# A change to a kernel

A Trainium2 kernel in raw Bass. Each change is traced through the code before it is run; then its result is given, and at the end why.

## The inputs

From the reference program:

~~~python
kernel_name = 'mk_perceiver_d4_seqx_r4_54b6b7'
~~~

The reference program's inputs, by name, type and shape:

~~~text
x: float32 [1, 128, 256]
ctx_1024: float32 [1, 12544, 256]
_lenS2: int32 [1]
mask_1x1xSxS2_if1: int32 [1, 1, 128, 12544]
L0_xattn_Wq: float32 [256, 256]
L0_xattn_Wk: float32 [256, 256]
L0_xattn_Wv: float32 [256, 256]
L0_xattn_gru_wi: float32 [768, 256]
L0_xattn_gru_wh: float32 [768, 256]
L0_xattn_gru_bi: float32 [768]
L0_xattn_gru_bh: float32 [768]
L0_xattn_slot_norm_w: float32 [256]
L0_xattn_input_norm_w: float32 [256]
L0_attn_qK: float32 [256, 256]
L0_attn_qV: float32 [256, 256]
L0_attn_kK: float32 [256, 256]
L0_attn_kV: float32 [256, 256]
L0_attn_vK: float32 [256, 256]
L0_attn_vV: float32 [256, 256]
L0_attn_pK: float32 [256, 256]
L0_attn_pV: float32 [256, 256]
L0_attn_fK: float32 [1024, 256]
L0_attn_fV: float32 [1024, 256]
L0_ffn_w_gate: float32 [768, 256]
L0_ffn_w_up: float32 [768, 256]
L0_ffn_w_down: float32 [256, 768]
L1_xattn_W: float32 [256, 256]
L1_xattn_b: float32 [256]
L1_attn_Wqkv: float32 [768, 256]
L1_attn_bqkv: float32 [768]
L1_attn_Wo: float32 [256, 256]
L1_attn_bo: float32 [256]
L1_ffn_Wg: float32 [256, 16]
L1_ffn_w1: float32 [16, 256, 1024]
L1_ffn_w2: float32 [16, 1024, 256]
L2_xattn_w_q: float32 [256, 256]
L2_xattn_w_k: float32 [256, 256]
L2_xattn_w_v: float32 [256, 256]
L2_xattn_w_o: float32 [256, 256]
L2_attn_Wq: float32 [256, 256]
L2_attn_Wk: float32 [256, 256]
L2_attn_Wv: float32 [256, 256]
L2_attn_Wb: float32 [256, 4]
L2_attn_conv_w_q: float32 [256, 4]
L2_attn_conv_w_k: float32 [256, 4]
L2_attn_conv_w_v: float32 [256, 4]
L2_attn_fir_short_w: float32 [4, 64, 5]
L2_attn_fir_long_w: float32 [4, 64, 64]
L2_attn_mlp_w1: float32 [272, 256]
L2_attn_mlp_b1: float32 [256]
L2_attn_mlp_w2: float32 [256, 4]
L2_attn_mlp_b2: float32 [4]
L2_attn_logit_temp: float32 [1]
L2_attn_conv_res_logit: float32 [4]
L2_attn_rms_w: float32 [64]
L2_attn_Wo: float32 [256, 256]
L2_ffn_wqkv: float32 [2, 256, 1536]
L2_ffn_q_scale: float32 [2, 64]
L2_ffn_k_scale: float32 [2, 64]
L2_ffn_wo: float32 [2, 512, 256]
L2_ffn_ln_g: float32 [2, 256]
L2_ffn_ln_b: float32 [2, 256]
L2_ffn_w1: float32 [2, 256, 1364]
L2_ffn_b1: float32 [2, 1364]
L2_ffn_w2: float32 [2, 682, 256]
L2_ffn_b2: float32 [2, 256]
L3_attn_Wq: float32 [256, 1024]
L3_attn_bq: float32 [1024]
L3_attn_Wkv: float32 [256, 256]
L3_attn_bkv: float32 [256]
L3_attn_Wo: float32 [1024, 256]
L3_ffn_t_emb: float32 [4, 256]
L3_ffn_sw1: float32 [256, 512]
L3_ffn_sb1: float32 [512]
L3_ffn_sw3: float32 [256, 512]
L3_ffn_sb3: float32 [512]
L3_ffn_sw2: float32 [512, 256]
L3_ffn_sb2: float32 [256]
L3_ffn_w1: float32 [8, 256, 256]
L3_ffn_b1: float32 [8, 256]
L3_ffn_w2: float32 [8, 256, 256]
L3_ffn_b2: float32 [8, 256]
~~~

## The kernel

This version passes the check below. Parts that the changes do not touch are left out, as marked.

~~~python
from contextlib import ExitStack
import numpy as np
import concourse.bass as bass
from concourse import mybir
ALU = mybir.AluOpType
ACT = mybir.ActivationFunctionType
F32 = mybir.dt.float32
BF16 = mybir.dt.bfloat16
I32 = mybir.dt.int32
X_AXIS = mybir.AxisListType.X
PSUM_BANK = 512
P = 128
D = 256
DC = D // P
CTX = 12544
TILE = 7
GROUP = TILE * P
GROUPS = CTX // GROUP
# ... lines 19 to 24 left out
class Stage:
# ... lines 26 to 30 left out
    def sb(self, name, shape, dt=F32):
        return self.mem.enter_context(self.nc.sbuf_tensor(f"{self.name}_{name}", shape, dt))
    def psum(self, name, banks=1):
        return self.mem.enter_context(self.nc.psum_tensor(f"{self.name}_{name}", [P, banks * PSUM_BANK], F32))
    def pack(self, dram, spec):
        buf = self.sb("weights", [P, sum(n for _, n in spec)])
        at, parts = 0, {}
        for name, n in spec:
            parts[name] = buf[:, at:at + n]
            at += n
# ... lines 41 to 52 left out
    def link(ins):
        count[0] += 1
        ins.then_inc(sem, 1)
        eng.wait_ge(sem, count[0])
    return link
def await_count(eng, sem, count):
    if not (isinstance(count, int) and count <= 0):
# ... lines 60 to 62 left out
def spread(ap, n):
    return ap.unsqueeze(2).to_broadcast([ap.shape[0], ap.shape[1], n])
def repeat(ap, n):
    return ap.unsqueeze(1).to_broadcast([ap.shape[0], n, ap.shape[1]])
def product(pe, out, pairs):
    for i, (lhs, rhs) in enumerate(pairs):
        last = pe.matmul(out, lhs, rhs, start=i == 0, stop=i == len(pairs) - 1)
    return last
def transposes(pe, out, src, ident, n):
    for c in range(n):
        last = pe.transpose(out[:, c, :], src[:, c * P:(c + 1) * P], ident)
    return last
def norm_buffers(st, tag):
    return st.sb(f"{tag}_stats", [P, 6]), st.sb(f"{tag}_mv", [P, 4])
def norm_vector(dve, link, st, tag, x, out, bufs, eps=LN_EPS):
# ... lines 78 to 82 left out
    link(dve.reciprocal(mv[:, 2:3], mv[:, 3:4]))
# ... lines 84 to 88 left out
def softmax_vector(dve, link, st, tag, src, e, small, scale, mask=None):
    heads, n = e.shape[1], e.shape[2]
    if mask is not None:
        link(dve.scalar_tensor_tensor(out=e, in0=src, scalar=scale, in1=repeat(mask, heads),
                                      op0=ALU.mult, op1=ALU.add))
        src = e
    link(dve.tensor_reduce(small[:, 0, :], src, X_AXIS, ALU.max))
    dve.tensor_tensor(e, src, spread(small[:, 0, :], n), ALU.subtract).then_inc(st(f"{tag}_shifted"), 1)
    dve.wait_ge(st(f"{tag}_exp"), 1)
    link(dve.tensor_reduce(small[:, 1, :], e, X_AXIS, ALU.add))
    link(dve.reciprocal(small[:, 0, :], small[:, 1, :]))
    dve.tensor_tensor(e, e, spread(small[:, 0, :], n), ALU.mult).then_inc(st(f"{tag}_probs"), 1)
    dve.wait_ge(st(f"{tag}_probs"), 1)
def softmax_scalar(act, st, tag, e, scale):
    act.wait_ge(st(f"{tag}_shifted"), 1)
    act.activation(e, e, ACT.Exp, scale=scale).then_inc(st(f"{tag}_exp"), 1)
def residual_vector(dve, st, x, add, ready):
    dve.wait_ge(st(ready), 1)
    dve.tensor_tensor(x, x, add, ALU.add).then_inc(st("residual"), 1)
    dve.wait_ge(st("residual"), 1)
SLOT_SPEC = [("wq", DC * D), ("wk", DC * D), ("wv", DC * D), ("wi", DC * 3 * D), ("wh", DC * 3 * D),
# ... lines 110 to 115 stand in the diff
        square = st.sb("square", [P, 2 * HALF, D])
        square_d = st.sb("square_d", [P, TILE - TILE // 2, D])
        ms = st.sb("ms", [P, GROUPS * TILE])
        rows = T["ctx_rows"]
        with nc.Block() as block:
            @block.sync
            def _(sp):
                def load(i, b, first=False):
                    group, tile = (i * 2 + b, i * (2 * TILE) + b * TILE) if first else \
                        (sp.snap(i * 2 + b), sp.snap(i * (2 * TILE) + b * TILE))
                    if not first:
                        sp.wait_ge(st(f"rows_in{b}"), i * 16)
                    sp.dma_start(K.ctx[:, bass.ds(tile, TILE), 0:D],
                                 rows[bass.ds(group, 1)].rearrange("o p t d -> p (o t) d")
                                 ).then_inc(st(f"rows_in{b}"), 16)
                load(0, 0, first=True)
                load(0, 1, first=True)
                with sp.Fori(1, GROUPS // 2) as i:
                    load(i, 0)
                    load(i, 1)
            @block.scalar
            def _(act):
                def squares(i, b, first=False):
# ... lines 139 to 141 left out
                    for t in range(HALF):
                        tile = i * (2 * TILE) + b * TILE + t
                        act.activation(square[:, b * HALF + t:b * HALF + t + 1, :], K.ctx[:, bass.ds(tile, 1), 0:D], ACT.Square,
                                       accum_out=ms[:, bass.ds(tile, 1)]).then_inc(st("ms_s"), 1)
                squares(0, 0, first=True)
                squares(0, 1, first=True)
                with act.Fori(1, GROUPS // 2) as i:
# ... lines 149 to 151 left out
                act.activation(K.ctx[:, :, D], ms[:, :], ACT.Sqrt).then_inc(st("rms"), 1)
            @block.vector
            def _(dve):
                def squares(i, b, first=False):
                    dve.wait_ge(st(f"rows_in{b}"), i * 16 + 16)
                    some = bass.ds(i * (2 * TILE) + b * TILE + HALF, TILE - HALF)
                    if not first:
                        dve.wait_ge(st("ms_d"), i * 2 + b)
                    dve.tensor_tensor(square_d[:, :], K.ctx[:, some, 0:D], K.ctx[:, some, 0:D], ALU.mult).then_inc(st("squared"), 1)
                    dve.wait_ge(st("squared"), i * 2 + b + 1)
                    dve.tensor_reduce(ms[:, some], square_d[:, :], X_AXIS, ALU.add).then_inc(st("ms_d"), 1)
                squares(0, 0, first=True)
                squares(0, 1)
                with dve.Fori(1, GROUPS // 2) as i:
                    squares(i, 0)
                    squares(i, 1)
                dve.wait_ge(st("ms_s"), GROUPS * HALF)
                dve.wait_ge(st("ms_d"), GROUPS)
                link = linked(dve, st("ms_mean"))
                link(dve.tensor_scalar(ms[:, :], ms[:, :], 1.0 / D, SLOT_EPS, ALU.mult, ALU.add))
                dve.wait_ge(st("rms"), 1)
                dve.reciprocal(K.rinv[:, :], K.ctx[:, :, D]).then_inc(st("rinv"), 1)
                dve.wait_ge(st("rinv"), 1)
def stage_slots(nc, K, T):
    with Stage(nc, "slots") as st:
        wbuf, W = st.pack(nc, SLOT_SPEC)
# ... lines 178 to 184 stand in the diff
        normedT = st.sb("normedT", [P, DC, P])
        qT = st.sb("qT", [P, DC, P])
        qkT = st.sb("qkT", [P, DC, P])
        pooled = st.sb("pooled", [P, D + 1])
        pooledT = st.sb("pooledT", [P, DC, P])
        updT = st.sb("updT", [P, DC, P])
        gate = st.sb("gate", [P, 2 * D])
# ... lines 192 to 294 stand in the diff
                    act.activation(cand[:, :], cand[:, :], ACT.Tanh).then_inc(st("cand"), 1)
            @block.vector
            def _(dve):
# ... lines 298 to 303 stand in the diff
                    dve.tensor_scalar(small[:, 1:2], small[:, 0:1], 1.0 / D, SLOT_EPS, ALU.mult, ALU.add).then_inc(st("ms"), 1)
                    dve.wait_ge(st("rms"), it + 1)
# ... lines 306 to 367 stand in the diff
                    link(dve.tensor_tensor(hcand[:, :], hcand[:, :], gate[:, 0:D], ALU.mult))
                    dve.tensor_tensor(cand[:, :], cand[:, :], hcand[:, :], ALU.add).then_inc(st("cand_in"), 1)
                    dve.wait_ge(st("cand"), it + 1)
                    link(dve.tensor_tensor(hcand[:, :], slots[:, :], cand[:, :], ALU.subtract))
                    link(dve.tensor_tensor(hcand[:, :], hcand[:, :], gate[:, D:2 * D], ALU.mult))
                    link(dve.tensor_tensor(slots[:, :], hcand[:, :], cand[:, :], ALU.add))
                link(dve.tensor_tensor(K.x, K.x, slots[:, :], ALU.add))
def probs_transposed(pe, st, tag, out, e, ident):
    pe.wait_ge(st(f"{tag}_probs"), 1)
    for h in range(e.shape[1]):
        last = pe.transpose(out[:, h, :], e[:, h, :], ident)
    last.then_inc(st(f"{tag}_probsT_mm"), 1)
PATT = [("kk", DC * D), ("kv", DC * D), ("qk", DC * D), ("qv", DC * D), ("vk", DC * D), ("vv", DC * D),
        ("pk", DC * D), ("pv", DC * D), ("fk", DC * 4 * D), ("fv", 4 * DC * D), ("head_mask", 8)]
HEADS16 = 16
HEAD16 = D // HEADS16
def stage_pattention(nc, K, T):
    with Stage(nc, "patt") as st:
        wbuf, W0 = st.pack(nc, PATT)
        W = {n: chunks(ap, 4 * D if n == "fk" else D) for n, ap in W0.items() if n != "head_mask"}
# ... lines 388 to 394 left out
        qT = st.sb("qT", [P, DC, P])
# ... lines 396 to 404 left out
        sc = st.psum("scores", 4)
        mm = st.psum("mm", 4)
        heads = sc[:, :].rearrange("p (h k) -> p h k", k=P)
        headsT = mm[:, :].rearrange("p (h k) -> p h k", k=P)
        s_of = {"k": sc[:, 0:D], "q": sc[:, 512:512 + D], "v": sc[:, 1024:1024 + D], "p": sc[:, 1536:1536 + D]}
        t_of = {n: mm[:, 512 * i:512 * i + D].rearrange("p (c k) -> p c k", k=P) for i, n in enumerate("kqvp")}
        hT_mm = mm[:, 1536:1536 + D].rearrange("p (c k) -> p c k", k=P)
        kT_mm = sc[:, 0:D].rearrange("p (c k) -> p c k", k=P)
        qT_mm = sc[:, 512:512 + D].rearrange("p (c k) -> p c k", k=P)
        v_mm = sc[:, 1024:1024 + D]
        o_mm, oT_mm = sc[:, 0:D], sc[:, 512:512 + D].rearrange("p (c k) -> p c k", k=P)
        p_mm = mm[:, 0:D]
        h2T_mm = mm[:, 512:512 + D].rearrange("p (c k) -> p c k", k=P)
        f_sc = sc[:, 0:4 * D]
        fT_mm = mm[:, 0:4 * D].rearrange("p (c k) -> p c k", k=P)
        f_mm = sc[:, 1536:1536 + D]
        with nc.Block() as block:
# ... lines 422 to 435 left out
            def _(pe):
# ... lines 437 to 445 left out
                for n, out in (("k", kT_mm), ("q", qT_mm)):
# ... lines 447 to 452 left out
                pe.wait_ge(st("qT"), 1)
                pe.wait_ge(st("v"), 1)
                pe.wait_ge(st("kblk"), 1)
                for c in range(DC):
                    for j in range(2):
                        last = pe.matmul(heads[:, 8 * c + 4 * j:8 * c + 4 * j + 4, :], qT[:, c], kblk[:, c, 4 * j:4 * j + 4, :],
# ... lines 459 to 485 left out
            def _(dve):
# ... lines 487 to 491 left out
                for n in "kqv":
                    dve.wait_ge(st(f"{n}_scores"), 1)
                    softmax_vector(dve, link, st, n, s_of[n].unsqueeze(1), e[n][:, :], small[:, :, 0:1], 1.0)
# ... lines 495 to 502 left out
                dve.wait_ge(st("qT_mm"), 1)
                dve.tensor_copy(qT[:, :], qT_mm).then_inc(st("qT"), 1)
# ... lines 505 to 530 left out
QFFN = 768
# ... lines 532 to 536 left out
def stage_quantised(nc, K, T):
    with Stage(nc, "quant") as st:
        wbuf, W = st.pack(nc, QUANT_SPEC)
# ... lines 540 to 549 left out
        gate = st.sb("gate", [P, QFFN])
# ... lines 551 to 567 left out
        with nc.Block() as block:
# ... lines 569 to 572 left out
            def _(act):
                norm_scalar(act, st, "ln", lnb)
                act.wait_ge(st("gate_ready"), 1)
                act.activation(sig[:, :], gate[:, :], ACT.Sigmoid).then_inc(st("sigmoid"), 1)
            @block.gpsimd
            def _(pool):
                for i in range(5):
                    pool.wait_ge(st("row_max"), i + 1)
                    pool.partition_all_reduce(small[:, 1:2], small[:, 0:1], P,
                                              bass.bass_isa.ReduceOp.max).then_inc(st("all_max"), 1)
            @block.tensor
            def _(pe):
# ... lines 585 to 595 left out
                for mm, wT, done in ((mm_up, upT, "up_mm"), (mm_gate, gateT, "gate_mm")):
                    for a, b in ((0, 512), (512, QFFN)):
                        last = product(pe, mm[:, a:b], [(hT[:, c], wT[:, c, a:b]) for c in range(DC)])
                    last.then_inc(st(done), 1)
# ... lines 600 to 604 left out
            def _(dve):
                link = linked(dve, st("vector_step"))
                def quantise(n, x, src, signal):
                    dve.tensor_reduce(small[:, 0:1], src, X_AXIS, ALU.max, apply_absolute_value=True).then_inc(st("row_max"), 1)
# ... lines 609 to 623 left out
                dve.tensor_tensor(blocks, blocks, spread(bmax[:, :], QBLOCK), ALU.mult).then_inc(st("weights_q"), 1)
# ... lines 625 to 645 left out
class CtxAttention:
    def __init__(self, st, K, T, scale, qT, pad=None, load_rows=False):
        self.load_rows = load_rows
        self.st, self.K, self.T, self.scale, self.qT, self.pad = st, K, T, scale, qT, pad
        self.ctxT = st.sb("ctxT", [P, 2, DC, GROUP])
# ... lines 651 to 654 left out
        scores = st.psum("scores", 4)
        self.sc = [scores[:, b * 1024:b * 1024 + GROUP] for b in range(2)]
        self.turned = st.psum("turned", 2)
        self.eT_mm = self.turned[:, 0:GROUP].rearrange("p (t k) -> p t k", k=P)
        self.at = st.psum("attended", 1)[:, 0:D]
    def sync(self, sp):
        st = self.st
        def load(i, b, first=False):
            group = i * 2 + b
            if not first:
                group, done = sp.snap(i * 2 + b), sp.snap(i + 0)
                sp.wait_ge(st(f"scored{b}"), done)
            sp.dma_start(self.ctxT[:, b], self.T["ctxT"][bass.ds(group, 1)].rearrange("o p c m -> p (o c) m")
                         ).then_inc(st(f"ctxT_in{b}"), 16)
            if self.load_rows:
                tile = i * (2 * TILE) + b * TILE
                if not first:
                    tile, before = sp.snap(tile), sp.snap(i * 16)
                    sp.wait_ge(st(f"rows_in{b}"), before)
                sp.dma_start(self.K.ctx[:, bass.ds(tile, TILE), 0:D], self.T["ctx_rows"][bass.ds(group, 1)].rearrange("o p t d -> p (o t) d")
                             ).then_inc(st(f"rows_in{b}"), 16)
        load(0, 0, first=True)
        load(0, 1, first=True)
# ... lines 678 to 680 left out
    def tensor(self, pe):
        st, K = self.st, self.K
        ctxT, e, eT = self.ctxT, self.e, self.eT
        def score(i, b, first=False):
            pe.wait_ge(st(f"ctxT_in{b}"), i * 16 + 16)
            if not first:
                pe.wait_ge(st(f"exp{b}"), i)
            for lo, hi in ((0, KEYS_A), (KEYS_A, GROUP)):
                last = product(pe, self.sc[b][:, lo:hi], [(self.qT[:, c], ctxT[:, b, c, lo:hi]) for c in range(DC)])
            last.then_inc(st(f"scored{b}"), 1)
        def turn(i, b, first=False):
            pe.wait_ge(st(f"exp{b}"), i + 1)
# ... lines 693 to 697 left out
        def attend(i, b, first=False):
            if self.load_rows:
                pe.wait_ge(st(f"rows_in{b}"), i * 16 + 16)
            pe.wait_ge(st("turned"), i * 4 + 2 * b + 2)
            if not first:
                pe.wait_ge(st("added"), i * 2 + b)
            for t in range(TILE):
                last = pe.matmul(self.at.unsqueeze(1), eT[:, b, t], K.ctx[:, bass.ds(i * (2 * TILE) + b * TILE + t, 1), 0:D],
                                 start=t == 0, stop=t == TILE - 1)
            last.then_inc(st("attended"), 1)
        score(0, 0, first=True)
        score(0, 1, first=True)
        turn(0, 0, first=True)
        attend(0, 0, first=True)
# ... lines 712 to 720 left out
    def scalar(self, act):
        st = self.st
        def exponentials(i, b, first=False):
            act.wait_ge(st("shift"), i * 2 + b + 1)
            src = self.sc[b] if self.pad is None else self.e[:, b]
            if not first:
                act.wait_ge(st("turned_mm"), i * 2 + b - 1)
            run = self.run[:, b]
            act.activation(self.e[:, b], src, ACT.Exp, bias=run[:, 1:2], scale=self.scale if self.pad is None else 1.0,
                           accum_out=run[:, 4:5]).then_inc(st(f"exp{b}"), 1)
            act.activation(run[:, 3:4], run[:, 2:3], ACT.Exp).then_inc(st("decay"), 1)
# ... lines 732 to 734 left out
        exponentials(0, 0, first=True)
        turned(0, 0)
        exponentials(0, 1, first=True)
# ... lines 738 to 743 left out
    def vector(self, dve):
        st, acc, run = self.st, self.acc, self.run
        sem, count = st("flash_step"), [0]
        limit = scale_of_max = -1.0 if self.pad is not None else -self.scale
        def maximum(i, b, first=False):
            n = (i * 2 + b) * STEPS
            new, old = run[:, b], run[:, 1 - b]
            dve.wait_ge(st(f"scored{b}"), i + 1)
            if not first:
                dve.wait_ge(st("added"), i * 2 + b - 1)
            src = self.sc[b]
            if self.pad is not None:
                keypos, start = self.pad
                if not first:
                    dve.wait_ge(st(f"exp{b}"), i)
# ... lines 759 to 766 left out
            dve.tensor_reduce(new[:, 5:6], src, X_AXIS, ALU.max).then_inc(sem, 1)
# ... lines 768 to 781 left out
        def add(i, b):
            dve.wait_ge(st("decay"), i * 2 + b + 1)
            dve.wait_ge(st("attended"), i * 2 + b + 1)
            dve.scalar_tensor_tensor(out=acc[:, D:D + 1], in0=acc[:, D:D + 1], scalar=run[:, b, 3:4], in1=run[:, b, 4:5],
                                     op0=ALU.mult, op1=ALU.add).then_inc(st("added_sum"), 1)
            dve.scalar_tensor_tensor(out=acc[:, 0:D], in0=acc[:, 0:D], scalar=run[:, b, 3:4], in1=self.at,
                                     op0=ALU.mult, op1=ALU.add).then_inc(st("added"), 1)
            dve.wait_ge(st("added_sum"), i * 2 + b + 1)
            dve.wait_ge(st("added"), i * 2 + b + 1)
# ... lines 791 to 793 left out
        maximum(0, 0, first=True)
        dve.wait_ge(st("shift"), 1)
        turned(0, 0)
        maximum(0, 1, first=True)
# ... lines 798 to 810 left out
        dve.reciprocal(run[:, 0, 6:7], acc[:, D:D + 1]).then_inc(st("rsum"), 1)
        dve.wait_ge(st("rsum"), 1)
        dve.tensor_scalar(acc[:, 0:D], acc[:, 0:D], run[:, 0, 6:7], None, ALU.mult).then_inc(st("pooled"), 1)
        dve.wait_ge(st("pooled"), 1)
PADDED_SPEC = [("w", DC * D), ("b", D), ("keypos", GROUP), ("qpos", 1)]
def stage_padded_xattn(nc, K, T):
    with Stage(nc, "padded") as st:
        wbuf, W = st.pack(nc, PADDED_SPEC)
# ... lines 819 to 826 left out
        mm = st.psum("mm", 1)
        mmT = mm[:, 0:D].rearrange("p (c k) -> p c k", k=P)
        with nc.Block() as block:
# ... lines 830 to 839 left out
            def _(pe):
                pe.wait_ge(st("ln_done"), 1)
                transposes(pe, mmT, h, K.ident, DC).then_inc(st("hT_mm"), 1)
                pe.wait_ge(st("hT"), 1)
                flash.tensor(pe)
                pe.wait_ge(st("pooled"), 1)
                transposes(pe, mmT, flash.acc, K.ident, DC).then_inc(st("oT_mm"), 1)
# ... lines 847 to 850 left out
            def _(dve):
# ... lines 852 to 854 left out
                dve.tensor_copy(hT[:, :], mmT).then_inc(st("hT"), 1)
# ... lines 856 to 864 left out
                dve.tensor_copy(oT[:, :], mmT).then_inc(st("oT"), 1)
                link(dve.tensor_tensor(K.x, K.x, W["b"], ALU.add))
                residual_vector(dve, st, K.x, mm[:, D:2 * D], "y_mm")
def stage_plain_xattn(nc, K, T):
    with Stage(nc, "plain") as st:
# ... lines 870 to 873 left out
        mm = st.psum("mm", 1)
        mmT = mm[:, 0:D].rearrange("p (c k) -> p c k", k=P)
        with nc.Block() as block:
# ... lines 877 to 884 left out
            def _(pe):
                pe.wait_ge(st("ln_done"), 1)
                transposes(pe, mmT, h, K.ident, DC).then_inc(st("hT_mm"), 1)
# ... lines 888 to 890 left out
            def _(dve):
# ... lines 892 to 894 left out
                dve.tensor_copy(hT[:, :], mmT).then_inc(st("hT"), 1)
# ... lines 896 to 899 left out
def stage_folded_attention(nc, K, T):
    with Stage(nc, "folded") as st:
        wbuf, W = st.pack(nc, FOLD_SPEC)
# ... lines 903 to 908 left out
        qT = st.sb("qT", [P, DC, P])
# ... lines 910 to 917 left out
        sc = st.psum("scores", 4)
        mm = st.psum("mm", 4)
# ... lines 920 to 927 left out
        with nc.Block() as block:
# ... lines 929 to 946 left out
            def _(pe):
# ... lines 948 to 957 left out
                last.then_inc(st("qkT_mm"), 1)
# ... lines 959 to 975 left out
            def _(dve):
# ... lines 977 to 985 left out
                dve.wait_ge(st("qkT_mm"), 1)
# ... lines 987 to 1003 left out
RING = 4
def stage_experts(nc, K, T):
    with Stage(nc, "moe") as st:
        wbuf, W = st.pack(nc, MOE_SPEC)
# ... lines 1008 to 1027 left out
        mm, mm2 = st.psum("mm", 1), st.psum("mm2", 1)
        mmT = mm[:, 0:D].rearrange("p (c k) -> p c k", k=P)
# ... lines 1030 to 1040 left out
        with nc.Block() as block:
            @block.sync
            def _(sp):
                sp.dma_start(wbuf[:, :], T["w_moe"]).then_inc(st("weights"), 16)
                def load(e, b):
                    at = e
                    if not isinstance(e, int):
                        at, done = sp.snap(e), sp.snap(e - RING + 1)
                        sp.wait_ge(st("hid_mm"), done)
                    sp.dma_start(w1[:, b], T["moe_w1"][bass.ds(at, 1)].rearrange("o (c p) f -> p (o c) f", p=P)
                                 ).then_inc(st(f"w1_in{b}"), 16)
                    if not isinstance(e, int):
                        sp.wait_ge(st("res_mm"), done)
                    sp.dma_start(w2[:, b], T["moe_w2"][bass.ds(at, 1)].rearrange("o (c p) f -> p (o c) f", p=P)
                                 ).then_inc(st(f"w2_in{b}"), 16)
# ... lines 1056 to 1062 left out
            def _(pe):
# ... lines 1064 to 1097 left out
                def step(i, b):
# ... lines 1099 to 1112 left out
                    if not (isinstance(i, int) and e < 2):
                        two = (i, b - 2) if b > 1 else (i - 1, RING + b - 2)
# ... lines 1115 to 1186 left out
def stage_cross_heads(nc, K, T):
    with Stage(nc, "cross") as st:
        wbuf, W = st.pack(nc, CROSS_SPEC)
        wq, wk, wv, wo = (chunks(W[n], D) for n in ("wq", "wk", "wv", "wo"))
        ctxT = st.sb("ctxT", [P, DC, GROUP])
# ... lines 1192 to 1204 left out
        top = st.sb("top", [P, HEADS16])
# ... lines 1206 to 1211 left out
        sc = st.psum("scores", 4)
        turned = st.psum("turned", 2)[:, 0:GROUP].rearrange("p (t k) -> p t k", k=P)
        mm = st.psum("mm", 1)
        attended = [bank[:, 0:6 * (HEAD16 + 1)].rearrange("p (a s d) -> p a s d", a=2, s=3)
                    for bank in (st.psum("attended", 1), mm)]
        mmT = mm[:, 0:D].rearrange("p (c k) -> p c k", k=P)
        SCALE = HEAD16 ** -0.5
        def scores(a):
# ... lines 1220 to 1233 left out
        with nc.Block() as block:
            @block.sync
            def _(sp):
                sp.dma_start(wbuf[:, :], T["w_cross"]).then_inc(st("weights"), 16)
                def load(g, first=False):
                    at = g
                    if not first:
                        at, keys_done = sp.snap(g + 0), sp.snap(g * 8)
                        sp.wait_ge(st("projected"), keys_done)
                    sp.dma_start(ctxT[:, :], T["ctxT"][bass.ds(at, 1)].rearrange("o p c m -> p (o c) m")
                                 ).then_inc(st("ctxT_in"), 16)
                    if not first:
                        mask_done = sp.snap(g + 0)
                        sp.wait_ge(st("mask"), mask_done)
                    sp.dma_start(mask_int[:, :], T["mask"][bass.ds(at, 1)].rearrange("o p m -> p (o m)")
                                 ).then_inc(st("mask_in"), 16)
# ... lines 1250 to 1253 left out
            def _(pool):
# ... lines 1255 to 1261 left out
                def group(g, par, first, last):
# ... lines 1263 to 1273 left out
            def _(pe):
# ... lines 1275 to 1278 left out
                qT_mm = mm[:, D:2 * D].rearrange("p (c k) -> p c k", k=P)
# ... lines 1280 to 1305 left out
                def attend(g, par, j, a):
                    m = g * HEADS16 + 2 * j + a
                    hd, out = 2 * j + a, attended[j % 2][:, a]
                    parts = ((top_half(eT[:, j % 2, a]), ("copied",)), (top_half(rest[:, j % 2, a]), ("rest",)),
                             (third[:, j % 2, a], ("third",)))
                    await_count(pe, st("added"), g * PAIRS16 + j - 1)
                    if j == 0 and a == 0:
                        pe.wait_ge(st("values_third"), g + 1)
                    for n, (part, signals) in enumerate(parts):
                        for signal in signals:
                            pe.wait_ge(st(signal), m + 1)
                        for t in range(TILE):
                            v = values[:, bass.ds(par * TILE + t, 1), hd, 0:3 - n, :].rearrange("p o s d -> p (o s) d")
                            last = pe.matmul(out[:, 0:3 - n], part[:, t], top_half(v),
                                             start=n == 0 and t == 0, stop=n == 2 and t == TILE - 1, skip_group_check=True)
                    last.then_inc(st("attended"), 1)
                def group(g, par, first, last):
                    def score(j, a):
                        await_count(pe, st(f"masked{a}"), g * PAIRS16 + j)
                        hd = 2 * j + a
                        for lo, hi in ((0, KEYS_A), (KEYS_A, GROUP)):
                            last = pe.matmul(scores(a)[:, lo:hi].unsqueeze(1), qblk[:, hd // 8, hd % 8],
                                             keysT[:, bass.ds(par * DC + hd // 8, 1), lo:hi], start=True, stop=True)
                        last.then_inc(st(f"scored{a}"), 1)
# ... lines 1330 to 1364 left out
            def _(act):
# ... lines 1366 to 1377 left out
                def group(g, par, first, last):
                    def exponentials(j, a):
                        act.wait_ge(st("shift"), g * PAIRS16 + j + 1)
                        rows = s[:, j % 2, a]
                        act.activation(rows, rows, ACT.Exp, bias=run[:, j, 3, a:a + 1], scale=SCALE).then_inc(st(f"exp{a}"), 1)
# ... lines 1383 to 1402 left out
            def _(dve):
# ... lines 1404 to 1427 left out
                def add(g, j):
                    n = g * PAIRS16 + j
                    mine = acc[:, 2 * j:2 * j + 2]
                    dve.wait_ge(st("decay"), n + 1)
                    dve.tensor_tensor(mine, mine, spread(run[:, j, 4], HEAD16 + 1), ALU.mult).then_inc(st("add_step"), 1)
                    dve.wait_ge(st("attended"), g * HEADS16 + 2 * j + 2)
                    dve.tensor_reduce(new[:, :], attended[j % 2].rearrange("p a s d -> p a d s"), X_AXIS, ALU.add).then_inc(st("add_step"), 1)
                    dve.wait_ge(st("add_step"), n * 2 + 2)
                    dve.tensor_tensor(mine, mine, new[:, :], ALU.add).then_inc(st("added"), 1)
                    dve.wait_ge(st("added"), n + 1)
                def group(g, par, first, last):
# ... lines 1439 to 1503 left out
def stage_delta(nc, K, T):
    with Stage(nc, "delta") as st:
        wbuf, W = st.pack(nc, DELTA_SPEC)
# ... lines 1507 to 1540 left out
        probs = st.sb("probs", [P, HEADS4, 4])
# ... lines 1542 to 1550 left out
        def two(ap):
            return ap.rearrange("p (c k) -> p c k", k=P)
        heads_of = lambda ap: ap.rearrange("p (h d) -> p h d", d=HEAD64)
        with nc.Block() as block:
# ... lines 1555 to 1558 left out
            def _(pe):
# ... lines 1560 to 1582 left out
                qT, kT, kbT = T3[:, 0], T3[:, 1], T3[:, 2]
                for hd in range(HEADS4):
                    rows = slice(HEAD64 * (hd % 2), HEAD64 * (hd % 2) + HEAD64)
                    at, c = slice(hd * P, (hd + 1) * P), hd // 2
# ... lines 1587 to 1782 left out
IC = INNER // P
# ... lines 1784 to 1790 left out
def stage_local(nc, K, T):
    with Stage(nc, "local") as st:
        wbuf, W = st.pack(nc, LOCAL_SPEC)
        rbuf = st.sb("rotary", [P, sum(n for _, n in ROTARY_SPEC)])
        at, R = 0, {}
# ... lines 1796 to 1806 left out
        qkT = st.sb("qkT", [P, 2, IC, P])
# ... lines 1808 to 1819 left out
        mm = [st.psum(f"mm{i}", 1) for i in range(2)]
        three = lambda ap: ap.rearrange("p (c k) -> p c k", k=P)
        with nc.Block() as block:
# ... lines 1823 to 1895 left out
            def _(dve):
# ... lines 1897 to 1900 left out
                for n in range(LAYERS):
# ... lines 1902 to 1912 left out
                    both = big[0][:, :].rearrange("p (h d) -> p h d", d=HEAD64)
# ... lines 1914 to 1927 left out
                    dve.tensor_copy(qkT[:, :].rearrange("p a c k -> p (a c) k"), three(big[2][:, :])).then_inc(st("qkT"), 1)
# ... lines 1929 to 1961 left out
MQA_HEADS = 8
MQA_SPEC = [("wq", DC * MQA_HEADS * P), ("wkv", DC * 2 * P), ("bq", MQA_HEADS), ("bk", 1), ("bv", P), ("peT", P),
            ("wo", MQA_HEADS * D)]
def stage_mqa(nc, K, T):
    with Stage(nc, "mqa") as st:
        wbuf, W = st.pack(nc, MQA_SPEC)
        wq, wkv, wo = chunks(W["wq"], MQA_HEADS * P), chunks(W["wkv"], 2 * P), chunks(W["wo"], D)
        h = st.sb("h", [P, D])
        hT = st.sb("hT", [P, DC, P])
        qT = st.sb("qT", [P, MQA_HEADS, P])
# ... lines 1972 to 1979 left out
        mm = st.psum("mm", 1)
# ... lines 1981 to 2037 left out
        wbuf, W = st.pack(nc, HASH_SPEC)
# ... lines 2039 to 2052 left out
        mm, mm_s1, mm_s3 = st.psum("mm", 1), st.psum("mm_s1", 1), st.psum("mm_s3", 1)
# ... lines 2054 to 2141 left out
def layouts(a):
# ... lines 2143 to 2147 left out
    ctx = a["ctx_1024"].reshape(GROUPS, TILE, P, D)
# ... lines 2149 to 2152 left out
        wq=in_chunks(g("Wq").T), wk=in_chunks(g("Wk")), wv=in_chunks(g("Wv").T), wi=in_chunks(g("gru_wi").T),
        wh=in_chunks(g("gru_wh").T), bi=on_all(g("gru_bi")), bh=on_all(g("gru_bh")),
# ... lines 2155 to 2179 left out
        wq=in_chunks(g("Wq")), wk=in_chunks(g("Wk")), wv=in_chunks(g("Wv")), wb=in_chunks(g("Wb")),
# ... lines 2181 to 2218 left out
def perceiver(nc, T, out):
    keep = ExitStack()
    with keep:
        def sb(name, shape, dt=F32):
            return keep.enter_context(nc.sbuf_tensor(name, shape, dt))
        K = Kept()
        out_written = nc.alloc_semaphore(name="out_written")
        K.x = sb("x_kept", [P, D])[:, :]
        consts = sb("consts", [P, 3 * P])
        K.ident, K.causal, K.before = (consts[:, i * P:(i + 1) * P] for i in range(3))
# ... lines 2229 to 2257 left out
    T = {}
    for name, a in arrays.items():
        T[name] = nc.dram_tensor(f"in_{name}", a.shape, mybir.dt.from_np(a.dtype), kind="ExternalInput").ap()
    out = nc.dram_tensor("out_0", (P, D), F32, kind="ExternalOutput").ap()
    for name, shape in SCRATCH.items():
        T[name] = nc.dram_tensor(name, shape, F32, kind="Internal").ap()
# ... lines 2264 to 2266 left out
~~~

## The check

Each version is built for the chip and then run in the instruction-level simulator with its race detector on. The run must end, and the outputs must be finite and agree with the reference within bounds. A version can fail by a data race, a semaphore race, a deadlock, NaN or inf, wrong values, a read of memory that it has not written, or a refusal by the build. The simulator fills memory that was never written with NaN and refuses most reads of bytes that still belong to an earlier tile.

## Change 1, to the kernel above

~~~diff
--- before.py
+++ after.py
@@ -110,6 +110,8 @@
              ("bi", 3 * D), ("bh", 3 * D), ("slot_w", D), ("in_w", DC)]
 SLOT_ITERS = 3
 SLOT_EPS = 1e-6
+SLOT_LAG = 2
+HELD = SLOT_LAG + 1
 def stage_context(nc, K, T, name="load"):
     with Stage(nc, name) as st:
         HALF = TILE // 2
@@ -178,7 +180,7 @@
         wq, wk, wv = (chunks(W[n], D) for n in ("wq", "wk", "wv"))
         wi, wh = chunks(W["wi"], 3 * D), chunks(W["wh"], 3 * D)
         ctxT = st.sb("ctxT", [P, 2, DC, GROUP])
-        probs = st.sb("probs", [P, 2, TILE, P])
+        probs = st.sb("probs", [P, HELD, TILE, P])
         slots = st.sb("slots", [P, D])
         normed = st.sb("normed", [P, D])
         slotsT = st.sb("slotsT", [P, DC, P])
@@ -192,103 +194,102 @@
         cand = st.sb("cand", [P, D])
         hcand = st.sb("hcand", [P, D])
         small = st.sb("small", [P, 8])
-        rg = st.sb("rg", [P, 2, 4, TILE])
+        top = st.sb("top", [P, HELD, TILE])
+        bias = st.sb("bias", [P, HELD, TILE])
+        total = st.sb("total", [P, HELD, TILE])
+        weight = st.sb("weight", [P, HELD, TILE])
         lnb = norm_buffers(st, "ln")
         scores = st.psum("scores", 4)
         attended = st.psum("attended", 2)
         mm = st.psum("mm", 2)
+        two = lambda ap: ap.rearrange("p (c k) -> p c k", k=P)
         sc = [scores[:, b * 1024:b * 1024 + GROUP].rearrange("p (t k) -> p t k", k=P) for b in range(2)]
         at = [attended[:, b * 512:b * 512 + D + 1] for b in range(2)]
-        mmT = mm[:, 0:512].rearrange("p (a c k) -> p a c k", a=2, k=P)
+        slotsT_mm, normedT_mm = two(attended[:, 0:D]), two(mm[:, 0:D])
+        qT_mm, qkT_mm = two(mm[:, 512:512 + D]), two(mm[:, 512 + D:1024])
+        pooledT_mm, updT_mm = two(scores[:, 0:D]), two(scores[:, 512:512 + D])
         rz, hn, inn = mm[:, 0:512], mm[:, 512:768], mm[:, 768:1024]
-        PAIRS = GROUPS // 2
+        def tiles(g):
+            return slice(g * TILE, (g + 1) * TILE)
         with nc.Block() as block:
             @block.sync
             def _(sp):
                 sp.dma_start(wbuf[:, :], T["w_slots"]).then_inc(st("weights"), 16)
-                def load(i, n, b, first=False):
-                    if first:
-                        group = i * 2 + b
-                    else:
-                        group, done = sp.snap(i * 2 + b), sp.snap(n)
-                        sp.wait_ge(st(f"scored{b}"), done)
-                    sp.dma_start(ctxT[:, b], T["ctxT"][bass.ds(group, 1)].rearrange("o p c m -> p (o c) m")
-                                 ).then_inc(st(f"ctxT_in{b}"), 16)
-                for it in range(SLOT_ITERS):
-                    load(0, it * PAIRS, 0, first=it == 0)
-                    load(0, it * PAIRS, 1, first=it == 0)
-                    with sp.Fori(1, PAIRS) as i:
-                        load(i, i + it * PAIRS, 0)
-                        load(i, i + it * PAIRS, 1)
+                for n in range(SLOT_ITERS * GROUPS):
+                    g, b = n % GROUPS, n % 2
+                    if n >= 2:
+                        sp.wait_ge(st("scored"), n - 1)
+                    sp.dma_start(ctxT[:, b], T["ctxT"][g:g + 1].rearrange("o p c m -> p (o c) m")).then_inc(st(f"ctxT_in{b}"), 16)
             @block.tensor
             def _(pe):
+                def score(n):
+                    b = n % 2
+                    pe.wait_ge(st(f"ctxT_in{b}"), (n // 2) * 16 + 16)
+                    if n >= 2:
+                        pe.wait_ge(st("exp"), n - 1)
+                    for t in range(TILE):
+                        last = product(pe, sc[b][:, t], [(ctxT[:, b, c, t * P:(t + 1) * P], qkT[:, c]) for c in range(DC)])
+                    last.then_inc(st("scored"), 1)
+                def attend(n):
+                    g, b = n % GROUPS, n % 2
+                    pe.wait_ge(st("probs"), n + 1)
+                    if n >= 2:
+                        pe.wait_ge(st("added"), n - 1)
+                    for t in range(TILE):
+                        last = pe.matmul(at[b], probs[:, n % HELD, t], K.ctx[:, g * TILE + t, :], start=t == 0, stop=t == TILE - 1)
+                    last.then_inc(st("attended"), 1)
                 pe.wait_ge(st("weights"), 16)
                 for it in range(SLOT_ITERS):
                     pe.wait_ge(st("normed"), it + 1)
-                    transposes(pe, mmT[:, 0], slots, K.ident, DC)
-                    transposes(pe, mmT[:, 1], normed, K.ident, DC).then_inc(st("slotsT_mm"), 1)
+                    transposes(pe, normedT_mm, normed, K.ident, DC).then_inc(st("normedT_mm"), 1)
+                    transposes(pe, slotsT_mm, slots, K.ident, DC).then_inc(st("slotsT_mm"), 1)
                     pe.wait_ge(st("normedT"), it + 1)
                     for c in range(DC):
-                        last = product(pe, mmT[:, 0, c], [(wq[:, k, c * P:(c + 1) * P], normedT[:, k]) for k in range(DC)])
+                        last = product(pe, qT_mm[:, c], [(wq[:, k, c * P:(c + 1) * P], normedT[:, k]) for k in range(DC)])
                     last.then_inc(st("q_mm"), 1)
                     pe.wait_ge(st("qT"), it + 1)
                     for c in range(DC):
-                        last = product(pe, mmT[:, 1, c], [(wk[:, k, c * P:(c + 1) * P], qT[:, k]) for k in range(DC)])
+                        last = product(pe, qkT_mm[:, c], [(wk[:, k, c * P:(c + 1) * P], qT[:, k]) for k in range(DC)])
                     last.then_inc(st("qk_mm"), 1)
                     pe.wait_ge(st("qkT"), it + 1)
-                    def score(n, b, first=False):
-                        pe.wait_ge(st(f"ctxT_in{b}"), n * 16 + 16)
-                        if not first:
-                            pe.wait_ge(st(f"exp{b}"), n)
-                        for t in range(TILE):
-                            last = product(pe, sc[b][:, t], [(ctxT[:, b, c, t * P:(t + 1) * P], qkT[:, c]) for c in range(DC)])
-                        last.then_inc(st(f"scored{b}"), 1)
-                    def attend(i, n, b):
-                        pe.wait_ge(st(f"probs{b}"), n + 1)
-                        if not (isinstance(n, int) and n == 0):
-                            pe.wait_ge(st(f"added{b}"), n)
-                        for t in range(TILE):
-                            last = pe.matmul(at[b].unsqueeze(1), probs[:, b, t],
-                                             K.ctx[:, bass.ds(i * (2 * TILE) + b * TILE + t, 1), :],
-                                             start=t == 0, stop=t == TILE - 1)
-                        last.then_inc(st(f"attended{b}"), 1)
-                    n0 = it * PAIRS
-                    score(n0, 0, first=it == 0)
-                    score(n0, 1, first=it == 0)
-                    attend(0, n0, 0)
-                    with pe.Fori(1, PAIRS) as i:
-                        score(i + n0, 0)
-                        attend(i - 1, i - 1 + n0, 1)
-                        score(i + n0, 1)
-                        attend(i, i + n0, 0)
-                    attend(PAIRS - 1, PAIRS - 1 + n0, 1)
+                    for g in range(GROUPS + SLOT_LAG):
+                        n = it * GROUPS + g
+                        if g < GROUPS:
+                            score(n)
+                        if g >= SLOT_LAG:
+                            attend(n - SLOT_LAG)
+                    pe.wait_ge(st("slotsT"), it + 1)
+                    product(pe, hn, [(slotsT[:, k], wh[:, k, 2 * D:]) for k in range(DC)])
+                    for k in range(DC):
+                        pe.matmul(rz, slotsT[:, k], wh[:, k, 0:2 * D], start=k == 0, stop=False)
                     pe.wait_ge(st("pooled"), it + 1)
-                    transposes(pe, mmT[:, 0], pooled, K.ident, DC).then_inc(st("pooledT_mm"), 1)
+                    transposes(pe, pooledT_mm, pooled, K.ident, DC).then_inc(st("pooledT_mm"), 1)
                     pe.wait_ge(st("pooledT"), it + 1)
                     for c in range(DC):
-                        last = product(pe, mmT[:, 1, c], [(wv[:, k, c * P:(c + 1) * P], pooledT[:, k]) for k in range(DC)])
+                        last = product(pe, updT_mm[:, c], [(wv[:, k, c * P:(c + 1) * P], pooledT[:, k]) for k in range(DC)])
                     last.then_inc(st("upd_mm"), 1)
                     pe.wait_ge(st("updT"), it + 1)
-                    both = [(updT[:, k], wi[:, k, :]) for k in range(DC)] + [(slotsT[:, k], wh[:, k, :]) for k in range(DC)]
-                    product(pe, rz, [(a, w[:, 0:2 * D]) for a, w in both])
-                    product(pe, inn, [(a, w[:, 2 * D:]) for a, w in both[:DC]])
-                    product(pe, hn, [(a, w[:, 2 * D:]) for a, w in both[DC:]]).then_inc(st("gates_mm"), 1)
+                    for k in range(DC):
+                        last = pe.matmul(rz, updT[:, k], wi[:, k, 0:2 * D], start=False, stop=k == DC - 1)
+                    last.then_inc(st("rz_mm"), 1)
+                    product(pe, inn, [(updT[:, k], wi[:, k, 2 * D:]) for k in range(DC)]).then_inc(st("gates_mm"), 1)
             @block.scalar
             def _(act):
                 norm_scalar(act, st, "ln", lnb)
+                def exponentials(n):
+                    g, b, a = n % GROUPS, n % 2, n % HELD
+                    act.wait_ge(st("bias"), n + 1)
+                    for t in range(TILE):
+                        last = act.activation(probs[:, a, t], sc[b][:, t], ACT.Exp, bias=bias[:, a, t:t + 1],
+                                              scale=K.rinv[:, g * TILE + t:g * TILE + t + 1], accum_out=total[:, a, t:t + 1])
+                    last.then_inc(st("exp"), 1)
                 for it in range(SLOT_ITERS):
                     act.wait_ge(st("ms"), it + 1)
                     act.activation(small[:, 2:3], small[:, 1:2], ACT.Sqrt).then_inc(st("rms"), 1)
-                    def exponentials(n):
-                        for b in range(2):
-                            act.wait_ge(st(f"bias{b}"), n + 1)
-                            for t in range(TILE):
-                                last = act.activation(probs[:, b, t], sc[b][:, t], ACT.Exp, bias=rg[:, b, 1, t:t + 1],
-                                                      scale=rg[:, b, 0, t:t + 1], accum_out=rg[:, b, 2, t:t + 1])
-                            last.then_inc(st(f"exp{b}"), 1)
-                    exponentials(it * PAIRS)
-                    with act.Fori(1, PAIRS) as i:
-                        exponentials(i + it * PAIRS)
+                    for g in range(GROUPS):
+                        if g >= HELD:
+                            act.wait_ge(st("attended"), it * GROUPS + g - HELD + 1)
+                        exponentials(it * GROUPS + g)
                     act.wait_ge(st("gates_in"), it + 1)
                     act.activation(gate[:, :], gate[:, :], ACT.Sigmoid).then_inc(st("gates"), 1)
                     act.wait_ge(st("cand_in"), it + 1)
@@ -298,6 +299,25 @@
                 link = linked(dve, st("vector_step"))
                 norm_vector(dve, link, st, "ln", K.x, slots[:, :], lnb)
                 dve.wait_ge(st("weights"), 16)
+                def maxima(n):
+                    g, b, a = n % GROUPS, n % 2, n % HELD
+                    dve.wait_ge(st("scored"), n + 1)
+                    dve.tensor_reduce(top[:, a], sc[b], X_AXIS, ALU.max).then_inc(st("top"), 1)
+                    dve.wait_ge(st("top"), n + 1)
+                    dve.scalar_tensor_tensor(out=bias[:, a], in0=top[:, a], scalar=-1.0, in1=K.rinv[:, tiles(g)],
+                                             op0=ALU.mult, op1=ALU.mult).then_inc(st("bias"), 1)
+                def normalise(n):
+                    g, a = n % GROUPS, n % HELD
+                    dve.wait_ge(st("exp"), n + 1)
+                    dve.reciprocal(top[:, a], total[:, a]).then_inc(st("weight_step"), 1)
+                    dve.wait_ge(st("weight_step"), 2 * n + 1)
+                    dve.tensor_tensor(weight[:, a], top[:, a], K.rinv[:, tiles(g)], ALU.mult).then_inc(st("weight_step"), 1)
+                    dve.wait_ge(st("weight_step"), 2 * n + 2)
+                    dve.tensor_tensor(probs[:, a], probs[:, a], spread(weight[:, a], P), ALU.mult).then_inc(st("probs"), 1)
+                def add(n):
+                    dve.wait_ge(st("attended"), n + 1)
+                    dve.tensor_tensor(pooled[:, :], pooled[:, :], at[n % 2], ALU.add).then_inc(st("added"), 1)
+                    dve.wait_ge(st("added"), n + 1)
                 link(dve.tensor_tensor(W["bi"][:, 0:2 * D], W["bi"][:, 0:2 * D], W["bh"][:, 0:2 * D], ALU.add))
                 for it in range(SLOT_ITERS):
                     link(dve.tensor_tensor_reduce(normed[:, :], slots[:, :], slots[:, :], 1.0, 0.0, ALU.mult, ALU.add, small[:, 0:1]))
@@ -306,62 +326,37 @@
                     link(dve.reciprocal(small[:, 3:4], small[:, 2:3]))
                     dve.scalar_tensor_tensor(out=normed[:, :], in0=slots[:, :], scalar=small[:, 3:4], in1=W["slot_w"],
                                              op0=ALU.mult, op1=ALU.mult).then_inc(st("normed"), 1)
+                    dve.wait_ge(st("normedT_mm"), it + 1)
+                    dve.tensor_copy(normedT[:, :], normedT_mm).then_inc(st("normedT"), 1)
                     dve.wait_ge(st("slotsT_mm"), it + 1)
-                    dve.tensor_copy(slotsT[:, :], mmT[:, 0])
-                    dve.tensor_copy(normedT[:, :], mmT[:, 1]).then_inc(st("normedT"), 1)
+                    dve.tensor_copy(slotsT[:, :], slotsT_mm).then_inc(st("slotsT"), 1)
+                    link(dve.memset(pooled[:, :], 0.0))
                     dve.wait_ge(st("q_mm"), it + 1)
-                    dve.tensor_copy(qT[:, :], mmT[:, 0]).then_inc(st("qT"), 1)
+                    dve.tensor_copy(qT[:, :], qT_mm).then_inc(st("qT"), 1)
                     dve.wait_ge(st("qk_mm"), it + 1)
                     for c in range(DC):
-                        last = dve.tensor_scalar(qkT[:, c], mmT[:, 1, c], W["in_w"][:, c:c + 1], D ** -0.5, ALU.mult, ALU.mult)
+                        last = dve.tensor_scalar(qkT[:, c], qkT_mm[:, c], W["in_w"][:, c:c + 1], D ** -0.5, ALU.mult, ALU.mult)
                     last.then_inc(st("qkT"), 1)
-                    link(dve.memset(pooled[:, :], 0.0))
-                    n0 = it * PAIRS
-                    def maxima(i, b):
-                        dve.wait_ge(st(f"scored{b}"), i + n0 + 1)
-                        dve.tensor_reduce(rg[:, b, 3], sc[b], X_AXIS, ALU.max).then_inc(st("max_step"), 1)
-                        dve.tensor_copy(rg[:, b, 0], K.rinv[:, bass.ds(i * (2 * TILE) + b * TILE, TILE)]).then_inc(st("max_step"), 1)
-                        dve.wait_ge(st("max_step"), (i + n0) * 4 + 2 * b + 2)
-                        dve.scalar_tensor_tensor(out=rg[:, b, 1], in0=rg[:, b, 3], scalar=-1.0, in1=rg[:, b, 0],
-                                                 op0=ALU.mult, op1=ALU.mult).then_inc(st(f"bias{b}"), 1)
-                    def normalise(i, b):
-                        dve.wait_ge(st(f"exp{b}"), i + n0 + 1)
-                        dve.reciprocal(rg[:, b, 3], rg[:, b, 2]).then_inc(st("norm_step"), 1)
-                        dve.wait_ge(st("norm_step"), (i + n0) * 4 + 2 * b + 1)
-                        dve.tensor_tensor(rg[:, b, 2], rg[:, b, 3], rg[:, b, 0], ALU.mult).then_inc(st("norm_step"), 1)
-                        dve.wait_ge(st("norm_step"), (i + n0) * 4 + 2 * b + 2)
-                        dve.tensor_tensor(probs[:, b], probs[:, b], spread(rg[:, b, 2], P), ALU.mult).then_inc(st(f"probs{b}"), 1)
-                    def add(i, b):
-                        dve.wait_ge(st(f"attended{b}"), i + n0 + 1)
-                        dve.tensor_tensor(pooled[:, :], pooled[:, :], at[b], ALU.add).then_inc(st(f"added{b}"), 1)
-                    maxima(0, 0)
-                    maxima(0, 1)
-                    normalise(0, 0)
-                    normalise(0, 1)
-                    add(0, 0)
-                    with dve.Fori(1, PAIRS) as i:
-                        maxima(i, 0)
-                        dve.wait_ge(st("added0"), i + n0)
-                        add(i - 1, 1)
-                        normalise(i, 0)
-                        maxima(i, 1)
-                        dve.wait_ge(st("added1"), i + n0)
-                        add(i, 0)
-                        normalise(i, 1)
-                    dve.wait_ge(st("added0"), PAIRS + n0)
-                    add(PAIRS - 1, 1)
-                    dve.wait_ge(st("added1"), PAIRS + n0)
+                    for g in range(GROUPS + 1 + SLOT_LAG):
+                        n = it * GROUPS + g
+                        if g < GROUPS:
+                            maxima(n)
+                        if 1 <= g <= GROUPS:
+                            normalise(n - 1)
+                        if g >= 1 + SLOT_LAG:
+                            add(n - 1 - SLOT_LAG)
                     link(dve.tensor_scalar(small[:, 4:5], pooled[:, D:D + 1], SLOT_EPS, None, ALU.add))
                     link(dve.reciprocal(small[:, 5:6], small[:, 4:5]))
                     dve.tensor_scalar(pooled[:, 0:D], pooled[:, 0:D], small[:, 5:6], None, ALU.mult).then_inc(st("pooled"), 1)
                     dve.wait_ge(st("pooledT_mm"), it + 1)
                     for c in range(DC):
-                        last = dve.tensor_scalar(pooledT[:, c], mmT[:, 0, c], W["in_w"][:, c:c + 1], None, ALU.mult)
+                        last = dve.tensor_scalar(pooledT[:, c], pooledT_mm[:, c], W["in_w"][:, c:c + 1], None, ALU.mult)
                     last.then_inc(st("pooledT"), 1)
                     dve.wait_ge(st("upd_mm"), it + 1)
-                    dve.tensor_copy(updT[:, :], mmT[:, 1]).then_inc(st("updT"), 1)
+                    dve.tensor_copy(updT[:, :], updT_mm).then_inc(st("updT"), 1)
+                    dve.wait_ge(st("rz_mm"), it + 1)
+                    dve.tensor_tensor(gate[:, :], rz, W["bi"][:, 0:2 * D], ALU.add).then_inc(st("gates_in"), 1)
                     dve.wait_ge(st("gates_mm"), it + 1)
-                    dve.tensor_tensor(gate[:, :], rz, W["bi"][:, 0:2 * D], ALU.add).then_inc(st("gates_in"), 1)
                     link(dve.tensor_tensor(hcand[:, :], hn, W["bh"][:, 2 * D:], ALU.add))
                     link(dve.tensor_tensor(cand[:, :], inn, W["bi"][:, 2 * D:], ALU.add))
                     dve.wait_ge(st("gates"), it + 1)
~~~

### Trace

**Step 1. The hunks.**
- Constants: `SLOT_LAG = 2`, `HELD = 3`.
- `probs` grows from 2 to 3 slots of `[TILE, P]`.
- `rg` is replaced by `top`, `bias`, `total`, `weight`, each `[P, 3, 7]`. PSUM keeps 4+2+2 banks, but the views move: `slotsT_mm` in attended bank 0, `normedT_mm` in mm bank 0, `qT_mm`/`qkT_mm` in mm bank 1, `pooledT_mm`/`updT_mm` in scores banks 0/1.
- sync: an unrolled loop over n = 0..41, waiting on `scored`.
- tensor: unrolled `score`/`attend` with lag 2. `hn` and half of `rz` are issued before `pooled`; new `rz_mm`.
- scalar: `exponentials(n)` with slot n%3 and a wait on `attended`.
- vector: new `maxima`, `normalise`, `add`; an earlier memset of `pooled`; a separate `slotsT` signal; `gates_in` moves ahead of the `gates_mm` wait.

**Step 2. Loads.** GROUPS = 12544/896 = 14, and the index n is global, so b = n%2 alternates across iterations. Load n waits `scored >= n - 1`, meaning score(n-2), the last reader of `ctxT[:, b]`, is complete. score(n) waits `(n // 2) * 16 + 16`: n=0 gives 16, n=2 gives 32, n=41 gives 336. The same buffer's next load is issued only after score(n-2) has consumed its own full count, so one DMA per semaphore is in flight. The Trainium skill's warning about two in-flight DMAs filling one count does not bite.

**Step 3. Score banks.** sc[0] is scores banks 0-1, sc[1] banks 2-3; seven 128-column tiles never straddle a bank. score(n) waits `exp >= n - 1`, which is exp(n-2). That exponential waited `bias >= n - 1`, issued after the max reduction of the same sc[b] had been waited through `top`. Both readers are therefore finished. For n=14, the banks also held `pooledT_mm` and `updT_mm`; PE has waited `pooledT` and `updT`, closing that reuse.

**Step 4. Do three probs slots suffice?** exp(n) overwrites slot n%3, last used by n-3. ACT waits `it * GROUPS + g - HELD + 1`: for n=3 the value is 1, attend(0) complete; for n=13 it is 11, attend(10). For g=0..2 of the second iteration no such wait is written. n=14 takes slot 2, last used by n=11. ACT waits `bias >= 15`, and DVE reached maxima(14) only after add(13) waited `attended >= 14`. The slots are free there. The index n is global on ACT, PE and DVE, so 14 not dividing by 3 does no harm.

**Step 5. The small slots.** `bias[n%3]` is rewritten by maxima(n) after normalise(n-2) waited `exp >= n - 1`, so exp(n-3) has read it. `top[n%3]` was read by the weight-making of n-3 (reciprocal in, multiply out), whose `weight_step` wait of 2(n-3)+2 precedes. `total[n%3]` is rewritten by ACT after attend(n-3), which needed `probs`, produced after the reciprocal. `weight[n%3]` is read by the multiply of n-3; normalise(n) runs after add(n-3) waited on the attend consuming that product. Every read-after-write in `normalise` has a wait: 2n+1, then 2n+2. For n=0 these are 1 and 2; for n=41, 83 and 84. Each of these DVE counts comes from one engine in order.
Does `accum_out` add onto a stale `total`? The removed code reused `rg[:, b, 2]`, holding a weight left by DVE, as the same target and gave right values, so the output replaces what was there.

**Step 6. Deadlock, by trips.** Trip g: PE runs score(g), attend(g-2); DVE runs maxima(g), normalise(g-1), add(g-3); ACT runs exp(g).
- g=0: score(0), maxima(0), exp(0).
- g=1: score(1), maxima(1), normalise(0).
- g=2: score(2) needs exp(0); attend(0) needs `probs >= 1`, already made at g=1.
- g=3: exp(3) needs attend(0), PE trip 2; add(0) needs the same.
- g=7: score(7) needs exp(5); attend(5) needs normalise(5), DVE trip 6, and `added >= 4`, add(3), DVE trip 6. DVE trip 6 needs score(6), exp(5), attend(3), all earlier on PE. exp(5) needs attend(2), PE trip 4.
- Tail: PE g=14, 15 runs attend(12), attend(13); DVE g=14 runs normalise(13) and add(11), g=15 add(12), g=16 add(13), the last of 17 trips.
No wait points forward.

**Step 7. attended bank 0.** `slotsT_mm` lies under at[0]. attend(0) writes it with no direct wait on `slotsT`; PE waits that signal only after the loop. Can DVE still be reading? The copy precedes `link(dve.memset(pooled...))`, `qT`, `qkT` and normalise(0) on the VectorE queue. The Trainium skill calls that queue strict FIFO, so a completed `probs` signal implies the copy ended; these are reads, not the stale-read case it warns of. For n>=2, `added >= n - 1` names add(n-2), the last reader of the same bank except at n=14 and n=28, where the later `slotsT` copy is covered by the `probs` wait as for attend(0). In the next iteration the slots transpose waits `normed`, after every add. Closed.

**Step 8. mm banks and accumulation.** normedT in bank 0 is copied while PE transposes slots into attended bank 0: different banks. The q products go to mm bank 1 while DVE reads attended bank 0. The qk products follow `qT`, so the copy from bank 1 has ended. `hn` enters bank 1 after the `qkT` wait.
`rz` opens in bank 0 with `start=k == 0`, stays open over transposes and upd products in scores banks, then continues `start=False`. Does another start hit bank 0 between? `hn` is issued before and lives in bank 1; pooledT and updT are in scores. None does. `inn` starts in the bank with finished `hn`; the skill says a start clears bits, not data, and `hn` is never accumulated again. DVE reads rz (bank 0) while PE writes inn (bank 1): no collision. DVE reads hn and inn only after `gates_mm`.
The sums match the old ones: updT·wi plus slotsT·wh in rz.

**Step 9. Remaining vectors.** The early memset of `pooled` follows DVE's prior `pooledT_mm` wait, so PE's read is over; `link` orders it before add(0). Each add waits its own `added`. slotsT is rewritten after PE's later transpose signal, which follows the old matmuls in order. ACT's sigmoid waits `gates_in`, given after the gate write.

**Step 10. Legality and space.** `at[b]` is `[P, 257]`, matching `K.ctx[:, tile, :]`. `K.rinv` column scales are fp32 `[P, 1]` in SBUF and were written in `stage_context` under a DVE wait. Weights 25608 B, ctxT 14336, probs 10752, K.ctx 100744 if 98×257, and about 14 KiB of the rest come to roughly 166,000 B; unseen kept buffers are not counted, and growth is about 3.7 KB against ≈208 KiB.

**Step 11. Weighing.** No fault was found. The riskiest new access is attend(0) writing over `slotsT_mm`, closed by `pe.wait_ge(st("probs"), n + 1)` through VectorE's FIFO; next is the rotating `probs` slot, closed by ACT's `attended` wait. The forecast is a pass.

Verdict before the run: it passes the check (chance of passing: 87 in 100).

### Result

The version passed the check. It also gave the right result on a Trainium2 chip.

## Why change 1 passed

A near version failed with a data race:

~~~text
PsumBankConflict: PSUM bank conflict (core 0): DVE READ(slots_mm) and the earlier PE WRITE(slots_mm) both use PSUM bank 6, partitions 0-31, and nothing orders them: the earlier instruction is PE instruction #4 and engine DVE is only synchronized with PE instructions through #2.
Prior Instruction I-425 :  PE Matmult out=[dt.float32@slots_mm_set+128:[[1024, 128], [1, 128]]] in=[dt.float32@consts_set:[[384, 128], [1, 128]], dt.float32@slots_slots_set+128:[[256, 128], [1, 128]]] start_tensor_calc=True stop_tensor_calc=True is_transpose=True tile_size=(128, 128) tile_position=(0, 0)  update:S[slots_slotsT_mm]++1
[cut]
~~~

From that version to this one:

~~~diff
--- before.py
+++ after.py
@@ -206,5 +206,5 @@
         sc = [scores[:, b * 1024:b * 1024 + GROUP].rearrange("p (t k) -> p t k", k=P) for b in range(2)]
         at = [attended[:, b * 512:b * 512 + D + 1] for b in range(2)]
-        slotsT_mm, normedT_mm = two(mm[:, 0:D]), two(mm[:, D:2 * D])
+        slotsT_mm, normedT_mm = two(attended[:, 0:D]), two(mm[:, 0:D])
         qT_mm, qkT_mm = two(mm[:, 512:512 + D]), two(mm[:, 512 + D:1024])
         pooledT_mm, updT_mm = two(scores[:, 0:D]), two(scores[:, 512:512 + D])
~~~

The easiest place to break was the split of one transpose signal into two. PE issues `transposes(pe, normedT_mm, ...)`, signals `normedT_mm`, and goes straight on to `transposes(pe, slotsT_mm, ...)` with no wait. DVE waits only `normedT_mm` before `dve.tensor_copy(normedT[:, :], normedT_mm)`, so that copy may run while PE still writes the slots transpose.

What keeps this right is `slotsT_mm, normedT_mm = two(attended[:, 0:D]), two(mm[:, 0:D])`: the two live in different banks.

In the near version both were in `mm`, columns 0 to D and D to 2D, which is one bank of 512 fp32. Its message shows that pair: the earlier PE write is the transpose of `slots_slots_set+128` to `slots_mm_set+128`, carrying the `slots_slotsT_mm` increment, PE instruction #4; DVE reads the same bank, synchronized with PE only through #2, the last normed transpose. The DVE read is likely the `normedT` copy, as the message does not quote that instruction.

The rule is by bank and quadrant, not address: the PSUM page says disjoint columns of one bank still collide, and the message names bank 6.

The new home, attended bank 0, is free then: the previous adds precede `normed`, and the `slotsT` copy precedes the `probs` signal that attend(0) awaits.

The trace in hindsight. The forecast was right. Step 8 decided it: "normedT in bank 0 is copied while PE transposes slots into attended bank 0: different banks", the exact pair of the near version, closed by the right fact. Step 7 then covers the new location's reuse by attend(0).

Step 11 ranks attend(0) over `slotsT_mm` as riskiest; the near run shows the overlapped copy and transpose was the nearer danger.

Step 5's "needed `probs`, produced after the reciprocal" holds; the first three groups have no earlier reader of `total`. Step 6 is wrong in one phrase, "all earlier on PE": exp(5) runs on ACT. Its next sentence traces exp(5) back to attend(2) in PE trip 4, so the conclusion stands.

Step 10's space sum rested on left-out kept buffers; the accepted build settles it. Step 5's reading of `accum_out` as replacing rested on the passing kernel; the correct values settle it for this run.

To carry over. When one completion signal over two PSUM writes is split so that a reader starts after the first, check that the second write's destination is in another bank (or quadrant), since disjoint columns of one bank still conflict.
